# Two-layer transformer forward pass with attention, layer normalisation and feed-forward blocks

A Trainium2 kernel in raw Bass, and a series of changes to it. Each change is traced through the code, then its result is given.

Each layer runs in phases: layer normalisation with query, key and value projections, then attention, then output projection with feed-forward, while the activations stay in `X` in SBUF. The attention phase walks 16 groups of eight steps: the tensor engine makes score tiles for the next group, shifted transposed scores for the current one and the weighted sum over `v_group`, while the scalar engine takes exponentials into `probs`. The vector engine finds row maxima and normalises, the Pool splits maxima into three bf16 parts, copies values, masks the causal diagonal and prepares weights, and the sync engine moves rows by DMA. Every engine has its own instruction stream, and counting semaphores such as `st_tile`, `exp_done`, `pv_done`, `v_ready` and `max_copied` order the streams. Outside attention, `three_pass` forms a matrix product from high and low parts in three matmuls.

## The inputs

The reference program's inputs, by name, type and shape:

~~~text
L0_attn_x: float32 [4, 512, 512]
L0_attn_attn_qkvw: float32 [512, 1536]
L0_attn_attn_qkvb: float32 [1536]
L0_attn_attn_ow: float32 [512, 512]
L0_attn_attn_ob: float32 [512]
L0_ffn_q_scales: float32 [512, 16]
L0_ffn_q_vals: int32 [512, 16, 32]
L0_ffn_bias: float32 [512]
L1_attn_wq: float32 [512, 512]
L1_attn_wk: float32 [512, 512]
L1_attn_wv: float32 [512, 512]
L1_attn_wo: float32 [512, 512]
L1_ffn_k0: bool [512, 512]
L1_ffn_s0: float32 []
L1_ffn_k1: bool [512, 512]
L1_ffn_s1: float32 []
L1_ffn_k2: bool [512, 512]
L1_ffn_s2: float32 []
~~~

## The kernel

This version passes the check below. Parts that the changes do not touch are left out, as marked.

~~~python
from contextlib import ExitStack
import numpy as np
import concourse.bass as bass
from concourse import mybir
B, T, C = 4, 512, 512
HEADS = 32
HD = C // HEADS
P = 128
KT = C // P
QT = T // P
TILES = B * QT
GROUPS = B * KT
GH = P // HD
QH = 4
PARTS = 3
NEG = -1e30
SCALE = HD ** -0.5
EPS = 1e-5
EXC = round(C * 0.8)
INH = 0.8 / (1.0 - 0.8)
BLOCKS = ((0, 3), (3, 2), (5, 1))
QK_ROWS = HD * 6
MAX_ROWS = QK_ROWS + PARTS
ALU = mybir.AluOpType
ACT = mybir.ActivationFunctionType
# ... lines 26 to 30 left out
AX_X = mybir.AxisListType.X
IDENT, MASK = 0, P
COS, SIN, NSIN = 2 * P, 2 * P + QT, 2 * P + 2 * QT
SGN_MUL, SGN_ADD = 2 * P + 3 * QT, 2 * P + 3 * QT + KT
CONSTS = 2 * P + 3 * QT + 2 * KT
def table_of_constants():
    c = np.zeros((P, CONSTS), np.float32)
    r = np.arange(P)
    c[:, IDENT:IDENT + P] = np.eye(P)
    c[:, MASK:MASK + P] = np.where(r[None, :] > r[:, None], NEG, 0.0)
    pos = np.arange(T, dtype=np.float32).reshape(QT, P).T
    c[:, COS:COS + QT] = np.cos(pos)
    c[:, SIN:SIN + QT] = np.sin(pos)
    c[:, NSIN:NSIN + QT] = -np.sin(pos)
    w = np.where(np.arange(C) < EXC, 1.0, -INH).astype(np.float32).reshape(KT, P).T
    c[:, SGN_MUL:SGN_MUL + KT] = 2.0 * w
    c[:, SGN_ADD:SGN_ADD + KT] = -w
    return c
def wait(eng, sem, value):
    if not (isinstance(value, int) and value <= 0):
        eng.wait_ge(sem, value)
def gated_wait(eng, gate, sem, value):
    eng.wait_ge(sem, value)
    eng.memset(gate[:, :], 0.0)
class Memory:
    def __init__(self, nc, ctx, tag, side="left"):
        self.nc, self.ctx, self.tag, self.side, self.sems = nc, ctx, tag, side, []
    def sb(self, name, shape, dt=F32):
        return self.ctx.enter_context(self.nc.sbuf_tensor(f"{self.tag}_{name}", shape, dt, side=self.side))
    def bank(self, name):
        return self.ctx.enter_context(self.nc.psum_tensor(f"{self.tag}_{name}", [P, 512], F32))
    def sem(self, name):
        s = self.ctx.enter_context(self.nc.semaphore(f"{self.tag}_{name}"))
        self.sems.append(s)
        return s
    def clear_sems(self):
        with self.nc.Block() as block:
            @block.sync
            def _(sp):
                for s in self.sems:
                    sp.sem_clear(s)
def three_pass(pe, out, lhs_hi, lhs_lo, rhs_hi, rhs_lo, first, last):
    pe.matmul(out, lhs_hi, rhs_hi, start=first, stop=False)
    pe.matmul(out, lhs_hi, rhs_lo, start=False, stop=False)
    return pe.matmul(out, lhs_lo, rhs_hi, start=False, stop=last)
def over_batches(eng, tile):
    for qt in range(QT):
        tile(0, qt, True, True)
# ... lines 79 to 83 left out
def before(b, kt):
    return (b, kt - 1) if kt else (b - 1, QT - 1)
class QkvWeights:
    def __init__(self, nc, stack, layer, side):
        m = Memory(nc, stack, f"qkv{layer}", side)
        self.hi = m.sb("w_hi", [P, 3, KT, C], F32R)
        self.lo = m.sb("w_lo", [P, 3, KT, C], F32R)
def pre_phase(nc, layer, io, X, V, parts_dram, parts_out, const, weights):
# ... lines 92 to 94 left out
    with ExitStack() as ctx:
# ... lines 96 to 130 left out
        def xtile(j):
            return X[:, bass.ds(j * C, C)]
        def vslice(b, kt):
            return V[:, bass.ds(b * (QT * C), QT * C)].rearrange("p (g k c) -> p g k c", g=KT, k=QT)[:, :, kt, :]
        with nc.Block() as block:
            @block.sync
            def _(sp):
                if not rope:
                    def load_x(j):
                        wait(sp, x_in, 16 * j)
                        sp.dma_start(xtile(j), x_dram[j // QT][:, j % QT, :]).then_inc(x_in, 16)
                    def load_weights(n):
                        if n == 2:
                            sp.wait_ge(w_lo_done, KT)
                        sp.dma_start(w_raw[:, n % 2, :, :], w_dram[:, :, n * C:(n + 1) * C]).then_inc(w_in[n % 2], 16)
# ... lines 146 to 166 left out
            def _(act):
                def ln_std(j, par):
                    act.wait_ge(ln_step, 3 * j + 2)
                    act.activation(std[:, par, :], mean_var[:, par, 1:2], ACT.Sqrt, bias=eps[:, 0:1])\
                       .then_inc(std_done, 1)
                def x_high(j, par):
                    act.wait_ge(xT_done, j + 1)
                    act.activation(xT_hi[:, par, :], xT_bank[:, :], ACT.Copy).then_inc(xh_done, 1)
                def turn(j, kt, n):
                    if rope:
                        act.wait_ge(mm_done[n], j + 1)
                        act.activation(turned[:, n, :], out_bank[n][:, :], ACT.Copy,
                                       scale=const[:, COS + kt:COS + kt + 1]).then_inc(turn_done[n], 1)
                def split(b, kt, n):
# ... lines 181 to 183 left out
                    if kt % 2 == 0:
                        wait(act, parts_out[pair], 96 * b)
                    act.activation(parts[:, pair, n, 0, :, at:at + P],
                                   qkT_bank[n][:, :].rearrange("p (g t) -> p g t", g=KT), ACT.Copy)\
# ... lines 188 to 223 left out
            def _(dve):
                dve.memset(eps[:, :], EPS).then_inc(eps_set, 1)
                def ln(j, par):
                    if layer == 0:
                        gated_wait(dve, gate, x_in, 16 * j + 16)
                    dve.bn_stats(stats[:, par, :], xtile(j)).then_inc(ln_step, 1)
                    gated_wait(dve, gate, ln_step, 3 * j + 1)
                    dve.bn_aggr(mean_var[:, par, :], stats[:, par, :]).then_inc(ln_step, 1)
                    dve.wait_ge(std_done, j + 1)
                    dve.reciprocal(rstd[:, par, :], std[:, par, :]).then_inc(ln_step, 1)
                    dve.wait_ge(ln_step, 3 * j + 3)
                    wait(dve, xT_done, j - 1)
                    dve.tensor_scalar(xn[:, par, :], xtile(j), mean_var[:, par, 0:1], rstd[:, par, 0:1],
                                      ALU.subtract, ALU.mult).then_inc(xn_done, 1)
                def x_low(j, par):
                    dve.wait_ge(xh_done, j + 1)
                    dve.tensor_tensor(xT_lo[:, par, :], xT_bank[:, :], xT_hi[:, par, :], ALU.subtract)\
                       .then_inc(xl_done, 1)
                def evacuate(b, kt, n):
# ... lines 243 to 252 left out
                    else:
# ... lines 254 to 259 left out
                        dve.scalar_tensor_tensor(o[:, 1, :], x[:, 0, :], const[:, SIN + kt:SIN + kt + 1],
                                                 t[:, 1, :], ALU.mult, ALU.add).then_inc(ev_done[n], 1)
                def split(b, kt, n):
                    j = 4 * b + kt
# ... lines 264 to 302 left out
            def _(pe):
                ident = const[:, IDENT:IDENT + P]
                def x_transpose(j, par):
                    pe.wait_ge(xn_done, j + 1)
                    wait(pe, xl_done, j)
                    for k in range(KT):
                        t = pe.transpose(xT_bank[:, k * P:(k + 1) * P], xn[:, par, k * P:(k + 1) * P], ident)
                    t.then_inc(xT_done, 1)
                def project(j, par, n):
                    wait(pe, ev_done[n], j)
                    for k in range(KT):
                        if not rope and isinstance(j, int) and j == 0:
# ... lines 315 to 319 left out
                def qk_transpose(j, par, n):
                    pe.wait_ge(ev_done[n], j + 1)
                    wait(pe, r_done[n], j)
                    for g in range(KT):
                        t = pe.transpose(qkT_bank[n][:, g * P:(g + 1) * P], qk[:, n, par, g * P:(g + 1) * P], ident)
                    t.then_inc(qkT_done[n], 1)
# ... lines 326 to 343 left out
def split_by_pool(pool, hi, lo, raw, step, n):
    pool.tensor_scalar(hi, raw, 1.0, None, ALU.mult).then_inc(step, 1)
    pool.wait_ge(step, n + 1)
    pool.tensor_tensor(lo, raw, hi, ALU.subtract).then_inc(step, 1)
    pool.wait_ge(step, n + 2)
def token_tile(heads, b, qt):
    return heads[:, bass.ds(b * (QT * C), QT * C)].rearrange("p (g q c) -> p g q c", g=KT, q=QT)[:, :, qt, :]
class Post0Weights:
    def __init__(self, nc, stack):
        m = Memory(nc, stack, "post0w")
        self.hi = m.sb("w_hi", [P, 2, KT, C], F32R)
        self.lo = m.sb("w_lo", [P, 2, KT, C], F32R)
        self.bias = m.sb("bias", [P, 2, C])
        self.a_tile = m.sb("a_tile", [P, 2, C])
    def stage(self, m):
        self.raw = m.sb("w_raw", [P, 2, KT, C])
        self.codes = m.sb("codes", [P, KT, C], I32)
        self.scales = m.sb("scales", [P, KT, C])
        self.w_in = [m.sem(f"w_in{i}") for i in range(3)]
        self.step, self.bias_added = m.sem("w_step"), m.sem("bias_added")
# ... lines 364 to 373 left out
    def prepare(self, pool, t, s, const):
        if (t, s) == (0, 0):
            pool.wait_ge(self.w_in[0], 16)
            split_by_pool(pool, self.hi[:, 0, :, :], self.lo[:, 0, :, :], self.raw[:, 0, :, :], self.step, 0)
            pool.wait_ge(self.w_in[2], 32)
        if (t, s) == (1, 0):
            pool.wait_ge(self.w_in[1], 16 * 17)
            pool.tensor_scalar(self.raw[:, 1, :, :], self.codes[:, :, :], -128.0, None, ALU.add).then_inc(self.step, 1)
            pool.wait_ge(self.step, 3)
            pool.tensor_tensor(self.raw[:, 1, :, :], self.raw[:, 1, :, :], self.scales[:, :, :], ALU.mult)\
                .then_inc(self.step, 1)
            pool.wait_ge(self.step, 4)
        if (t, s) == (2, 0):
            split_by_pool(pool, self.hi[:, 1, :, :], self.lo[:, 1, :, :], self.raw[:, 1, :, :], self.step, 4)
    def add_bias(self, pool, t, X):
        x = X[:, bass.ds(t * C, C)]
        pool.tensor_tensor(x, x, self.bias[:, 0, :], ALU.add)
class Post1Weights:
    def __init__(self, nc, stack):
        m = Memory(nc, stack, "post1w")
        self.hi = m.sb("w_hi", [P, KT, C], F32R)
        self.lo = m.sb("w_lo", [P, KT, C], F32R)
        self.signs = m.sb("signs", [P, 3, KT, C], F32R)
        self.s_in = m.sb("s_in", [P, 3])
        self.s2x = m.sb("s2x", [P, 3])
        self.a_tile = m.sb("a_tile", [P, 2, C])
    def stage(self, m):
        self.raw = m.sb("w_raw", [P, KT, C])
        self.bits = m.sb("bits", [P, 3, KT, C], U8)
        self.w_in = [m.sem(f"w_in{i}") for i in range(2)]
        self.step = m.sem("w_step")
# ... lines 405 to 410 left out
    def prepare(self, pool, t, s, const):
        if t == 0 and s >= KT:
            k = s - KT
            pool.wait_ge(self.w_in[0], 16)
            split_by_pool(pool, self.hi[:, k, :], self.lo[:, k, :], self.raw[:, k, :], self.step, 2 * k)
        if t == 1 and s == 0:
            pool.wait_ge(self.w_in[1], 96)
            pool.tensor_scalar(self.s2x[:, :], self.s_in[:, :], 2.0, None, ALU.mult)
        if t == 1 or (t == 2 and s < KT):
            n, k = 2 * (t - 1) + s // KT, s % KT
            mul = const[:, SGN_MUL + k:SGN_MUL + k + 1] if n else 2.0
            add = const[:, SGN_ADD + k:SGN_ADD + k + 1] if n else -1.0
            pool.tensor_scalar(self.signs[:, n, k, :], self.bits[:, n, k, :], mul, add, ALU.mult, ALU.add)
def attention_phase(nc, layer, io, X, heads, parts_dram, parts_out, const, post):
    causal = layer == 1
    STEPS = 2 * QT
    SPAN = 1 if causal else 2
    with ExitStack() as stack:
        m = Memory(nc, stack, f"att{layer}", "right")
        q_rows = m.sb("q_rows", [P, 4, QH, T], BF16)
        k_rows = m.sb("k_rows", [P, 4, QH, T], BF16)
        v_group = m.sb("v_group", [P, 2, QT, GH, 2 * HD])
        probs = m.sb("probs", [P, 2, QH, T])
        row_max = m.sb("row_max", [P, 2, QT, QH])
        max_rest = m.sb("max_rest", [P, QT, QH])
        zeros = m.sb("zeros", [P, QT, QH])
        gate = m.sb("gate", [P, STEPS])
        max_parts = m.sb("max_parts", [P, QT, PARTS, QH], BF16)
        max_rows = m.sb("max_rows", [PARTS * QH, 2, T], BF16)
        sums = m.sb("sums", [P, QT, QH])
        o_rows = m.sb("o_rows", [P, T])
        identb = m.sb("identb", [P, P], BF16)
        maskb = m.sb("maskb", [P, P], BF16)
        if causal:
            s_wide, s_narrow, s_both = m.bank("s_3"), m.bank("s_1"), m.bank("s_0_2")
            s_bank = [s_both[:, 3 * P:], s_narrow[:, 0:2 * P], s_both[:, 0:3 * P], s_wide[:, :]]
        else:
            s_banks = stack.enter_context(nc.psum_tensor(f"att{layer}_s", [P, QT, 512], F32))
            s_bank = [s_banks[:, qt, :] for qt in range(QT)]
        S_ORDER = (0, 2, 1, 3) if causal else (0, 1, 2, 3)
        def with_bank(i):
            return max(i + 1, 2) if causal else i - i % SPAN + SPAN
        ST_BANKS = 3 if causal else 2
        st_bank = [m.bank(f"st{i}") for i in range(ST_BANKS)]
        o_bank = m.bank("o")
# ... lines 456 to 466 left out
        QK_DMAS = 12
        def st_use(s, h):
            slot = 4 * (s % 2) + h
            last = max(i for i in range(slot - 8, slot) if i % 8 % ST_BANKS == slot % ST_BANKS)
            return st_bank[slot % ST_BANKS], slot - last
        def loads(t, par):
            return 8 * QK_DMAS * (t - par) + 16 * QK_DMAS
        post.stage(m)
        a_in = m.sem("a_in")
        with nc.Block() as block:
            def over_groups(eng, group, head, tail):
                for t in range(head):
                    group(t, t % 2)
                pairs = (GROUPS - head - tail) // 2
                with eng.Fori(0, pairs) as i:
                    group(2 * i + head, head % 2)
                    group(2 * i + head + 1, (head + 1) % 2)
                for t in range(head + 2 * pairs, GROUPS):
                    group(t, t % 2)
            @block.sync
            def _(sp):
                def load(t, par, quad):
                    buf = 2 * par + quad
                    for k_part, (at, count) in enumerate(BLOCKS):
                        for rows, n in ((q_rows, 0), (k_rows, 1)):
                            for i in range(count):
                                src = parts_dram[bass.ds(t, 1), n, k_part if n else i, quad * 64:quad * 64 + 64, :]
                                sp.dma_start(rows[(at + i) * HD:(at + i + 1) * HD, buf, :, :],
                                             src.rearrange("o (h d) t -> d (o h) t", d=HD)).then_inc(qk_in[buf], 16)
                def place_max(v, par, quad):
                    sp.wait_ge(max_copied, v + 1)
                    for part in range(PARTS):
                        sp.dma_start(q_rows[QK_ROWS + part:QK_ROWS + part + 1, 2 * par + quad, :, :],
                                     max_rows[part * QH:(part + 1) * QH, quad, :]).then_inc(max_in[quad], 16)
                def group(t, par):
                    static = isinstance(t, int)
                    place_max(2 * t + 1, par, 1)
                    if not static or t + 2 < GROUPS:
                        sp.wait_ge(st_tile, 16 * (2 * t + 1))
                        load(t + 2, par, 0)
                    if not static or t + 1 < GROUPS:
                        place_max(2 * t + 2, 1 - par, 0)
                    if not static or t + 2 < GROUPS:
                        sp.wait_ge(st_tile, 16 * (2 * t + 2))
                        load(t + 2, par, 1)
# ... lines 512 to 525 left out
            def _(pool):
                for par in range(2):
                    pool.memset(v_group[:, par, :, :, :], 1.0).then_inc(ones_set, 1)
                for buf in range(4):
                    pool.wait_ge(ones_set, 2 + buf)
                    pool.memset(k_rows[QK_ROWS:MAX_ROWS, buf, :, :], -1.0).then_inc(ones_set, 1)
                pool.wait_ge(ones_set, 6)
                pool.memset(zeros[:, :, :], 0.0).then_inc(ones_set, 1)
                pool.wait_ge(ones_set, 7)
                def max_split(v, quad):
                    pool.wait_ge(s_max, 16 * (v + 1))
                    wait(pool, maxT_done, v)
                    pool.tensor_tensor(max_parts[:, :, 0, :], row_max[:, quad, :, :], zeros[:, :, :], ALU.add)\
                        .then_inc(part_step, 1)
                    pool.wait_ge(part_step, 3 * v + 1)
                    pool.tensor_tensor(max_rest[:, :, :], row_max[:, quad, :, :], max_parts[:, :, 0, :], ALU.subtract)\
                        .then_inc(part_step, 1)
                    pool.wait_ge(part_step, 3 * v + 2)
                    pool.tensor_tensor(max_parts[:, :, 1, :], max_rest[:, :, :], zeros[:, :, :], ALU.add)\
                        .then_inc(part_step, 1)
                    pool.wait_ge(part_step, 3 * v + 3)
                    pool.tensor_tensor(max_parts[:, :, 2, :], max_rest[:, :, :], max_parts[:, :, 1, :], ALU.subtract)\
                        .then_inc(parts_ready, 1)
                def copy_values(t, par, k):
                    src = heads[:, bass.ds(t * C, C)].rearrange("p (k h d) -> p k h d", k=QT, h=GH)
                    pool.tensor_copy(v_group[:, par, k, :, 0:HD], src[:, k, :, :]).then_inc(v_ready, 1)
                def group(t, par):
                    for s in range(STEPS):
                        if causal:
                            pool.wait_ge(exp_done, 4 * STEPS * t + 4 * s + 4)
                            pool.tensor_tensor(gate[:, s:s + 1], zeros[:, 0, 0:1], zeros[:, 0, 1:2], ALU.add)
                            q0 = s % QT * P
                            diagonal = probs[:, s % 2, :, q0:q0 + P]
                            pool.affine_select(diagonal, diagonal, [[0, QH], [1, P]], ALU.is_ge, 0.0, base=0,
                                               channel_multiplier=-1).then_inc(masked, 1)
                        if isinstance(t, int) and t < 3:
                            post.prepare(pool, t, s, const)
                        if not causal and s == QT:
                            post.add_bias(pool, t, X)
                        if 1 < s < 2 + QT and (not isinstance(t, int) or t + 1 < GROUPS):
                            wait(pool, pv_done, STEPS * t)
                            copy_values(t + 1, 1 - par, s - 2)
                        if s % QH == QH - 1 and (not isinstance(t, int) or t + 1 < GROUPS):
                            max_split(2 * t + 2 + s // QH, s // QH)
                for k in range(QT):
                    copy_values(0, 0, k)
                max_split(0, 0)
                max_split(1, 1)
                over_groups(pool, group, 3, 1)
            @block.vector
            def _(dve):
                dve.tensor_copy(identb[:, :], const[:, IDENT:IDENT + P]).then_inc(consts_set, 1)
                dve.tensor_copy(maskb[:, :], const[:, MASK:MASK + P]).then_inc(consts_set, 1)
                def head_max(v, quad, h):
                    for i in range(0, QT, SPAN):
                        qt = S_ORDER[i]
                        dve.wait_ge(s_tile, 16 * v + 4 * h + with_bank(i))
                        src = s_bank[qt] if causal else s_banks[:, qt:qt + SPAN, :]
                        dve.reduce_max(row_max[:, quad, qt:qt + SPAN, h:h + 1], src, AX_X)\
                           .then_inc(s_max, SPAN)
                def normalize(v, t, quad):
                    dve.wait_ge(oT_done, v + 1)
                    o = t_bank[:, :].rearrange("p (q h d) -> p q h d", q=QT, h=QH)
                    dve.reciprocal(sums[:, :, :], o[:, :, :, HD]).then_inc(sums_done, 1)
                    dve.wait_ge(sums_done, v + 1)
                    dst = heads[:, bass.ds(t * C, C)].rearrange("p (q c) -> p q c", q=QT)
                    dst = dst[:, :, quad * 64:quad * 64 + 64].rearrange("p q (h d) -> p q h d", h=QH)
                    inv = sums[:, :, :].unsqueeze(3).to_broadcast([P, QT, QH, HD])
                    dve.tensor_tensor(dst, o[:, :, :, 0:HD], inv, ALU.mult).then_inc(ctx_done, 1)
                def group(t, par):
                    static = isinstance(t, int)
                    for s in range(STEPS):
                        if not static or t + 1 < GROUPS:
                            head_max(2 * t + 2 + s // QH, s // QH, s % QH)
                        if s == 2 and not (static and t == 0):
                            normalize(2 * t - 1, t - 1, 1)
                        if s == 6:
                            normalize(2 * t, t, 0)
                for s in range(STEPS):
                    head_max(s // QH, s // QH, s % QH)
                over_groups(dve, group, 1, 1)
                normalize(2 * GROUPS - 1, GROUPS - 1, 1)
            @block.scalar
            def _(act):
                def copy_max(v, quad):
                    act.wait_ge(maxT_done, v + 1)
                    act.activation(max_rows[:, quad, :], t_half[0:PARTS * QH, 0:T], ACT.Copy).then_inc(max_copied, 1)
                def copy_out(v, step):
                    act.wait_ge(pv_done, step + 1)
                    act.activation(o_rows[:, :], o_bank[:, :], ACT.Copy).then_inc(o_copied, 1)
                def group(t, par):
                    first = isinstance(t, int) and t == 0
                    last = isinstance(t, int) and t + 1 == GROUPS
                    for s in range(STEPS):
                        k = s % QT
                        q0 = k * P if causal else 0
                        for h in range(QH):
                            act.wait_ge(st_tile, 4 * STEPS * t + 4 * s + h + 1)
                            act.activation(probs[:, s % 2, h, q0:T], st_use(s, h)[0][:, q0:T], ACT.Exp, scale=SCALE)\
                               .then_inc(exp_done, 1)
                            if s == 1 and h == 0 and not first:
                                copy_out(2 * t - 1, STEPS * t - 1)
                            if s == 1 and h == 1:
                                copy_max(2 * t + 1, 1)
                            if s == 5 and h == 0:
                                copy_out(2 * t, STEPS * t + 3)
                            if s == 5 and h == 1 and not last:
                                copy_max(2 * t + 2, 0)
                copy_max(0, 0)
                over_groups(act, group, 1, 1)
                copy_out(2 * GROUPS - 1, STEPS * GROUPS - 1)
            @block.tensor
            def _(pe):
                pe.wait_ge(consts_set, 2)
                def score_tile(v, buf, h, i):
                    qt = S_ORDER[i]
                    n = (qt + 1) * P if causal else T
                    wait(pe, s_max, 16 * v + 4 * h - QT + with_bank(i))
                    mm = pe.matmul(s_bank[qt], q_rows[0:QK_ROWS, buf, h, qt * P:(qt + 1) * P],
                                   k_rows[0:QK_ROWS, buf, h, 0:n], start=True, stop=not causal)
                    if causal:
                        mm = pe.matmul(s_bank[qt][:, n - P:n], identb[:, :], maskb[:, :], start=False, stop=True)
                    mm.then_inc(s_tile, 1)
                def shifted_tile(t, s, buf, h):
                    k = s % QT
                    q0 = k * P if causal else 0
                    bank, back = st_use(s, h)
                    wait(pe, exp_done, 4 * STEPS * t + 4 * s + h - back + 1)
                    mm = pe.matmul(bank[:, q0:T], k_rows[0:MAX_ROWS, buf, h, k * P:(k + 1) * P],
                                   q_rows[0:MAX_ROWS, buf, h, q0:T], start=True, stop=True)
                    mm.then_inc(st_tile, 1)
                def weigh(t, par, s):
                    k = s % QT
                    q0 = k * P if causal else 0
                    step = STEPS * t + s
                    if k == 0:
                        wait(pe, o_copied, 2 * t + s // QT)
                        pe.wait_ge(v_ready, QT * (t + 1))
                    if causal:
                        pe.wait_ge(masked, step + 1)
                    else:
                        pe.wait_ge(exp_done, 4 * step + 4)
                    for h in range(QH):
                        mm = pe.matmul(o_bank[32 * h:32 * h + 32, q0:T], v_group[:, par, k, s // QT * QH + h, :],
                                       probs[:, s % 2, h, q0:T], start=(k == 0), stop=(k == QT - 1))
                    mm.then_inc(pv_done, 1)
                def max_transpose(v):
                    pe.wait_ge(parts_ready, v + 1)
                    wait(pe, max_copied, v)
                    wait(pe, ctx_done, v - 2)
                    for qt in range(QT):
                        t = pe.transpose(t_half[0:PARTS * QH, qt * P:(qt + 1) * P],
                                         max_parts[:, qt, :, :], identb[:, :])
                    t.then_inc(maxT_done, 1)
                def out_transpose(v, maxima):
                    pe.wait_ge(o_copied, v + 1)
                    pe.wait_ge(max_copied, maxima)
                    wait(pe, ctx_done, v)
                    for qt in range(QT):
                        t = pe.transpose(t_bank[:, qt * P:(qt + 1) * P], o_rows[:, qt * P:(qt + 1) * P],
                                         const[:, IDENT:IDENT + P])
                    t.then_inc(oT_done, 1)
                def group(t, par):
                    first = isinstance(t, int) and t == 0
                    last = isinstance(t, int) and t + 1 == GROUPS
                    for s in range(STEPS):
                        quad = s // QT
                        if s % QT == 0:
                            if not last:
                                pe.wait_ge(qk_in[2 * (1 - par) + quad], loads(t + 1, 1 - par))
                            pe.wait_ge(max_in[quad], 16 * PARTS * (t + 1))
                        for h in range(ST_BANKS):
                            shifted_tile(t, s, 2 * par + quad, h)
                        if not last:
                            for i in range(QT):
                                score_tile(2 * t + 2 + quad, 2 * (1 - par) + quad, s % QT, i)
                        for h in range(ST_BANKS, QH):
                            shifted_tile(t, s, 2 * par + quad, h)
                        if s > 0:
                            weigh(t, par, s - 1)
                        elif not first:
                            weigh(t - 1, 1 - par, STEPS - 1)
                        if s == 0:
                            max_transpose(2 * t + 1)
                        if s == 2 and not first:
                            out_transpose(2 * t - 1, 2 * t + 2)
                        if s == 4 and not last:
                            max_transpose(2 * t + 2)
                        if s == 6:
                            out_transpose(2 * t, 2 * t + 2 if last else 2 * t + 3)
                for quad in range(2):
                    pe.wait_ge(qk_in[quad], loads(0, 0))
                    for h in range(QH):
                        for i in range(QT):
                            score_tile(quad, quad, h, i)
                pe.wait_ge(ones_set, 6)
                max_transpose(0)
                over_groups(pe, group, 1, 1)
                weigh(GROUPS - 1, 1, STEPS - 1)
                out_transpose(2 * GROUPS - 1, 2 * GROUPS)
        m.clear_sems()
def fetch_outputs(sp, heads, a_tile, b, qt, a_in, aT_done):
    j = QT * b + qt
    wait(sp, aT_done, j - 1)
    sp.dma_start(a_tile[:, qt % 2, :].rearrange("p (g c) -> p g c", g=KT), token_tile(heads, b, qt))\
      .then_inc(a_in[qt % 2], 16)
def outputs_in(b, qt):
    return 16 * (b * (QT // 2) + qt // 2)
def low_part(dve, out, bank, high):
    return dve.tensor_tensor(out, bank, high, ALU.subtract)
def post0_phase(nc, io, X, heads, const, weights, qkv):
    w_hi, w_lo, bias, a_tile = weights.hi, weights.lo, weights.bias, weights.a_tile
    with ExitStack() as stack:
# ... lines 739 to 761 left out
        def xtile(j):
            return X[:, bass.ds(j * C, C)]
        with nc.Block() as block:
            @block.sync
            def _(sp):
                def load_next(n):
                    wait(sp, next_split, 2 * n - 2)
                    name = ("L1_attn_wq", "L1_attn_wk", "L1_attn_wv")[n]
                    sp.dma_start(next_raw[:, n % 2, :, :], io[name].rearrange("(k p) n -> p k n", p=P)).then_inc(next_in, 16)
                def tile(b, qt, one, two):
                    if two:
                        fetch_outputs(sp, heads, a_tile, b + (qt + 2) // QT, (qt + 2) % QT, a_in, aT_done)
                    if isinstance(b, int) and b == B - 1 and qt == 0:
                        load_next(2)
# ... lines 776 to 779 left out
            def _(pool):
                def next_high(n):
                    pool.wait_ge(next_in, 16 * (n + 1))
                    pool.tensor_scalar(qkv.hi[:, n, :, :], next_raw[:, n % 2, :, :], 1.0, None, ALU.mult)\
                        .then_inc(next_split, 1)
                def next_low(n):
                    pool.wait_ge(next_split, 2 * n + 1)
                    pool.tensor_tensor(qkv.lo[:, n, :, :], next_raw[:, n % 2, :, :], qkv.hi[:, n, :, :], ALU.subtract)\
                        .then_inc(next_split, 1)
                def tile(b, qt, one, two):
                    j = QT * b + qt
                    pool.wait_ge(xn_done, j + 1)
                    pool.tensor_tensor(xtile(j), xtile(j), bias[:, 1, :], ALU.add).then_inc(bias_added, 1)
                    if isinstance(b, int) and b == 0:
                        if qt == 1:
# ... lines 795 to 809 left out
                def high(out, bank, ready, j, done):
                    act.wait_ge(ready, j + 1)
                    act.activation(out, bank, ACT.Copy).then_inc(done, 1)
                def a_high(j, par):
                    high(aT_hi[:, par, :], aT_bank[:, :], aT_done, j, ah_done)
                def ln_std(j):
                    act.wait_ge(ln_step, 3 * j + 2)
                    act.activation(std[:, :], mean_var[:, 1:2], ACT.Sqrt, bias=eps[:, 0:1]).then_inc(std_done, 1)
# ... lines 818 to 830 left out
            def _(dve):
                dve.memset(eps[:, :], EPS).then_inc(eps_set, 1)
                def a_low(j, par):
                    dve.wait_ge(ah_done, j + 1)
                    low_part(dve, aT_lo[:, par, :], aT_bank[:, :], aT_hi[:, par, :]).then_inc(al_done, 1)
                def attended(j, par):
                    dve.wait_ge(o_done, j + 1)
                    dve.tensor_tensor(xtile(j), o_bank[par][:, :], xtile(j), ALU.add).then_inc(o_read, 1)
                    gated_wait(dve, gate, o_read, j + 1)
                    dve.bn_stats(stats[:, :], xtile(j)).then_inc(ln_step, 1)
                    gated_wait(dve, gate, ln_step, 3 * j + 1)
                    dve.bn_aggr(mean_var[:, :], stats[:, :]).then_inc(ln_step, 1)
                def normalized(j, par):
                    dve.wait_ge(std_done, j + 1)
                    dve.reciprocal(rstd[:, :], std[:, :]).then_inc(ln_step, 1)
                    dve.wait_ge(ln_step, 3 * j + 3)
                    wait(dve, xT_done, j - 1)
                    dve.tensor_scalar(xn[:, par, :], xtile(j), mean_var[:, 0:1], rstd[:, 0:1],
                                      ALU.subtract, ALU.mult).then_inc(xn_done, 1)
                def final(j, par):
                    dve.wait_ge(bias_added, j + 1)
                    dve.wait_ge(f_done, j + 1)
                    dve.tensor_tensor(xtile(j), f_bank[par][:, :], xtile(j), ALU.add).then_inc(x_final, 1)
                def tile(b, qt, one, two):
                    j, par = QT * b + qt, qt % 2
# ... lines 856 to 872 left out
            def _(pe):
                ident = const[:, IDENT:IDENT + P]
                def a_transpose(b, qt):
                    wait(pe, al_done, QT * b + qt)
                    wait(pe, a_in[qt % 2], outputs_in(b, qt))
                    for g in range(KT):
                        t = pe.transpose(aT_bank[:, g * P:(g + 1) * P], a_tile[:, qt % 2, g * P:(g + 1) * P], ident)
                    t.then_inc(aT_done, 1)
                def x_transpose(j, par):
                    pe.wait_ge(xn_done, j + 1)
                    wait(pe, xl_done, j)
                    for k in range(KT):
                        t = pe.transpose(xT_bank[:, k * P:(k + 1) * P], xn[:, par, k * P:(k + 1) * P], ident)
                    t.then_inc(xT_done, 1)
                def product(bank, hi, lo, w, done):
                    for k in range(KT):
                        mm = three_pass(pe, bank[:, :], hi[:, k * P:(k + 1) * P], lo[:, k * P:(k + 1) * P],
                                        w_hi[:, w, k, :], w_lo[:, w, k, :], k == 0, k == KT - 1)
                    mm.then_inc(done, 1)
                def attended(j, par):
                    pe.wait_ge(al_done, j + 1)
                    wait(pe, o_read, j - 1)
                    product(o_bank[par], aT_hi[:, par, :], aT_lo[:, par, :], 0, o_done)
                def dequantized(j, par):
                    pe.wait_ge(xl_done, j + 1)
                    wait(pe, x_final, j - 1)
                    product(f_bank[par], xT_hi[:, par, :], xT_lo[:, par, :], 1, f_done)
                def tile(b, qt, one, two):
# ... lines 901 to 914 left out
def post1_phase(nc, X, heads, const, out, weights):
    a_tile, signs, s_in, s2x = weights.a_tile, weights.signs, weights.s_in, weights.s2x
    with ExitStack() as stack:
# ... lines 918 to 942 left out
        BANKS = 3 * QT
        def xtile(j):
            return X[:, bass.ds(j * C, C)]
        with nc.Block() as block:
            def over(eng, batch):
                batch(0, True)
                with eng.Fori(1, B - 1) as b:
                    batch(b, True)
                batch(B - 1, False)
# ... lines 952 to 955 left out
                def batch(b, more):
                    if more:
                        for qt in range(QT):
                            fetch_outputs(sp, heads, a_tile, b + 1, qt, a_in, aT_done)
# ... lines 960 to 962 left out
                def batch(b, more):
                    for qt in range(QT):
                        pool.wait_ge(x_final, QT * b + qt + 1)
                        pool.dma_start(out[bass.ds(b, 1), qt * P:(qt + 1) * P, :].rearrange("o p c -> (o p) c"),
                                       xtile(QT * b + qt)).then_inc(x_out, 16)
# ... lines 968 to 970 left out
            def _(act):
                def a_high(j, par):
                    act.wait_ge(aT_done, j + 1)
                    act.activation(aT_hi[:, par, :], aT_bank[:, :], ACT.Copy).then_inc(ah_done, 1)
                def ln_std(j):
                    act.wait_ge(ln_step, 3 * j + 2)
                    act.activation(std[:, :], mean_var[:, 1:2], ACT.Sqrt, bias=eps[:, 0:1]).then_inc(std_done, 1)
                def layer_high(b, n, features):
                    for k in features:
                        use = 2 * KT * b + KT * n + k
                        act.wait_ge(h_done, BANKS * b + KT * n + k + 1)
                        wait(act, hl_done, use - KT + 1)
                        act.activation(relu[:, k, :], h_bank[k % 2][:, :], ACT.Relu, scale=s2x[:, n:n + 1])\
                           .then_inc(relu_done, 1)
# ... lines 985 to 1020 left out
            def _(dve):
                dve.memset(eps[:, :], EPS).then_inc(eps_set, 1)
                def a_low(j, par):
                    dve.wait_ge(ah_done, j + 1)
                    low_part(dve, aT_lo[:, par, :], aT_bank[:, :], aT_hi[:, par, :]).then_inc(al_done, 1)
                def attended(j, par):
                    dve.wait_ge(o_done, j + 1)
                    dve.tensor_tensor(xtile(j), o_bank[par % 2][:, :], xtile(j), ALU.add).then_inc(o_read, 1)
                    gated_wait(dve, gate, o_read, j + 1)
                    dve.bn_stats(stats[:, :], xtile(j)).then_inc(ln_step, 1)
                    gated_wait(dve, gate, ln_step, 3 * j + 1)
                    dve.bn_aggr(mean_var[:, :], stats[:, :]).then_inc(ln_step, 1)
                def normalized(j, par):
# ... lines 1034 to 1038 left out
                def layer_low(b, n, features):
                    for k in features:
                        dve.wait_ge(hh_done, 2 * KT * b + KT * n + k + 1)
                        low_part(dve, act_lo[:, n + 1, k, :], relu[:, k, :], act_hi[:, n + 1, k, :])\
                            .then_inc(hl_done, 1)
                def batch(b, more):
# ... lines 1045 to 1070 left out
                    for qt in range(QT):
                        dve.wait_ge(h_done, BANKS * b + 2 * KT + qt + 1)
                        dve.scalar_tensor_tensor(xtile(QT * b + qt), h_bank[qt % 2][:, :], s_in[:, 2:3],
                                                 xtile(QT * b + qt), ALU.mult, ALU.add).then_inc(x_final, 1)
                a_low(0, 0)
                a_low(1, 1)
# ... lines 1077 to 1083 left out
            def _(pe):
                ident = const[:, IDENT:IDENT + P]
                def a_transpose(b, qt):
                    wait(pe, al_done, QT * b + qt)
                    wait(pe, a_in[qt % 2], outputs_in(b, qt))
                    for g in range(KT):
                        t = pe.transpose(aT_bank[:, g * P:(g + 1) * P], a_tile[:, qt % 2, g * P:(g + 1) * P], ident)
                    t.then_inc(aT_done, 1)
                def attended(j, par):
                    pe.wait_ge(al_done, j + 1)
                    wait(pe, o_read, j - 1)
                    for k in range(KT):
                        mm = three_pass(pe, o_bank[par][:, :], aT_hi[:, par, k * P:(k + 1) * P],
# ... lines 1097 to 1099 left out
                def bank_free(b, use):
                    if use < 2:
                        wait(pe, x_final, QT * b - 1 + use)
                    elif use < 2 * KT + 2:
                        pe.wait_ge(relu_done, 2 * KT * b + use - 1)
# ... lines 1105 to 1127 left out
                def turn(b):
                    for qt in range(QT):
                        pe.wait_ge(xn_done, QT * b + qt + 1)
                        wait(pe, xl_done, QT * b + qt - 1)
                        for k in range(KT):
                            t = pe.transpose(xT_bank[qt % 2][:, k * P:(k + 1) * P], xn[:, qt, k * P:(k + 1) * P], ident)
# ... lines 1134 to 1162 left out
def build(nc, io, out, phases=6):
    parts_dram = [nc.dram_tensor(f"qk_parts{i}", [GROUPS, 2, PARTS, P, T], BF16, kind="Internal").ap() for i in range(2)]
    with ExitStack() as ctx:
        m = Memory(nc, ctx, "main")
        X = m.sb("x", [P, TILES * C])
# ... lines 1168 to 1188 left out
TURNED = ("L0_ffn_q_scales", "L0_ffn_q_vals", "L1_attn_wq", "L1_attn_wk", "L1_attn_wv")
ROWS = ("L0_attn_attn_qkvb", "L0_attn_attn_ob", "L0_ffn_bias", "L1_ffn_s0", "L1_ffn_s1", "L1_ffn_s2")
# ... lines 1191 to 1203 left out
def kernel(**inputs):
# ... lines 1205 to 1208 left out
    io = {name: nc.dram_tensor(f"in_{name}", a.shape, mybir.dt.from_np(a.dtype), kind="ExternalInput").ap()
          for name, a in arrays.items()}
    out = nc.dram_tensor("out", (B, T, C), F32, kind="ExternalOutput").ap()
# ... lines 1212 to 1215 left out
~~~

## The check

Each version is built for the chip and then run in the instruction-level simulator with its race detector on. The run must end, and the outputs must be finite and agree with the reference within bounds. A version can fail by a data race (a PSUM bank conflict among them), a semaphore race, a deadlock, NaN or inf, wrong values, a read of memory that it has not written, or a refusal by the build. The simulator fills memory that was never written with NaN and refuses most reads of bytes that still belong to an earlier tile.

## Change 1, to the kernel above

~~~diff
--- before.py
+++ after.py
@@ -49,9 +49,9 @@
 def wait(eng, sem, value):
     if not (isinstance(value, int) and value <= 0):
         eng.wait_ge(sem, value)
-def gated_wait(eng, gate, sem, value):
-    eng.wait_ge(sem, value)
-    eng.memset(gate[:, :], 0.0)
+def gated_wait(dve, gate, sem, value):
+    dve.wait_ge(sem, value)
+    dve.memset(gate[:, :], 0.0)
 class Memory:
     def __init__(self, nc, ctx, tag, side="left"):
         self.nc, self.ctx, self.tag, self.side, self.sems = nc, ctx, tag, side, []
@@ -625,11 +625,11 @@
                                .then_inc(exp_done, 1)
                             if s == 1 and h == 0 and not first:
                                 copy_out(2 * t - 1, STEPS * t - 1)
-                            if s == 1 and h == 1:
+                            if s == 2 and h == 0:
                                 copy_max(2 * t + 1, 1)
                             if s == 5 and h == 0:
                                 copy_out(2 * t, STEPS * t + 3)
-                            if s == 5 and h == 1 and not last:
+                            if s == 6 and h == 0 and not last:
                                 copy_max(2 * t + 2, 0)
                 copy_max(0, 0)
                 over_groups(act, group, 1, 1)
@@ -705,11 +705,11 @@
                             weigh(t, par, s - 1)
                         elif not first:
                             weigh(t - 1, 1 - par, STEPS - 1)
-                        if s == 0:
+                        if s == 1:
                             max_transpose(2 * t + 1)
                         if s == 2 and not first:
                             out_transpose(2 * t - 1, 2 * t + 2)
-                        if s == 4 and not last:
+                        if s == 5 and not last:
                             max_transpose(2 * t + 2)
                         if s == 6:
                             out_transpose(2 * t, 2 * t + 2 if last else 2 * t + 3)
~~~

This change renames a parameter of `gated_wait` to `dve` and moves both `max_transpose` calls of a group one step later on the tensor engine and both `copy_max` calls one step later on the scalar engine. Two things are to be checked: whether `out_transpose` can still reach its `max_copied` count without a circular wait, and whether `place_max` still delivers `max_in` before the steps that wait for it.

`out_transpose(2 * t - 1, 2 * t + 2)` at tensor step 2 waits for `max_copied` at 2t + 2. One `copy_max(0, 0)` and two calls per group make `copy_max(2 * t + 1, 1)` the call that reaches it. That call stands behind exponential (2, 0), which needs `st_tile` at 32t + 9, and needs `maxT_done` at 2t + 2. The tensor engine issues that tile and, at step 1, that transpose before `out_transpose`. With two banks, head 3 of step 2 needs exponential 32t + 10, behind the copy, but the copy needs no tile after 32t + 9 and no transpose after that of step 1. At step 6 the count 2t + 3 rests on tile 32t + 25 and the transpose of step 5, both issued earlier. No wait closes a circle.

`place_max(2 * t + 1, par, 1)` is the (t + 1)-th to add 48 to `max_in[1]`, matching `16 * PARTS * (t + 1)` at step 4, and its copy leaves scalar step 2. `place_max(2 * t + 2, 1 - par, 0)` first passes at most `st_tile` 32t + 16, reached at tensor step 3, then uses the copy of scalar step 6; its reader is step 0 of group t + 1. The renamed parameter is passed by position.

Verdict: it passes the check.

Result: the version passed the check.

## Change 2, on top of change 1

~~~diff
--- before.py
+++ after.py
@@ -546,14 +546,15 @@
                     pool.wait_ge(part_step, 3 * v + 3)
                     pool.tensor_tensor(max_parts[:, :, 2, :], max_rest[:, :, :], max_parts[:, :, 1, :], ALU.subtract)\
                         .then_inc(parts_ready, 1)
-                def copy_values(t, par, k):
+                def group(t, par):
+                    wait(pool, pv_done, STEPS * (t - 1))
                     src = heads[:, bass.ds(t * C, C)].rearrange("p (k h d) -> p k h d", k=QT, h=GH)
-                    pool.tensor_copy(v_group[:, par, k, :, 0:HD], src[:, k, :, :]).then_inc(v_ready, 1)
-                def group(t, par):
+                    for k in range(QT):
+                        copy = pool.tensor_copy(v_group[:, par, k, :, 0:HD], src[:, k, :, :])
+                    copy.then_inc(v_ready, 1)
                     for s in range(STEPS):
                         if causal:
                             pool.wait_ge(exp_done, 4 * STEPS * t + 4 * s + 4)
-                            pool.tensor_tensor(gate[:, s:s + 1], zeros[:, 0, 0:1], zeros[:, 0, 1:2], ALU.add)
                             q0 = s % QT * P
                             diagonal = probs[:, s % 2, :, q0:q0 + P]
                             pool.affine_select(diagonal, diagonal, [[0, QH], [1, P]], ALU.is_ge, 0.0, base=0,
@@ -562,13 +563,8 @@
                             post.prepare(pool, t, s, const)
                         if not causal and s == QT:
                             post.add_bias(pool, t, X)
-                        if 1 < s < 2 + QT and (not isinstance(t, int) or t + 1 < GROUPS):
-                            wait(pool, pv_done, STEPS * t)
-                            copy_values(t + 1, 1 - par, s - 2)
                         if s % QH == QH - 1 and (not isinstance(t, int) or t + 1 < GROUPS):
                             max_split(2 * t + 2 + s // QH, s // QH)
-                for k in range(QT):
-                    copy_values(0, 0, k)
                 max_split(0, 0)
                 max_split(1, 1)
                 over_groups(pool, group, 3, 1)
@@ -660,7 +656,7 @@
                     step = STEPS * t + s
                     if k == 0:
                         wait(pe, o_copied, 2 * t + s // QT)
-                        pe.wait_ge(v_ready, QT * (t + 1))
+                        pe.wait_ge(v_ready, t + 1)
                     if causal:
                         pe.wait_ge(masked, step + 1)
                     else:
~~~

This change copies all four value blocks at the head of their own group with one `v_ready` increment, and drops the `gate` instruction before `affine_select`. Two things are to be checked: whether `pv_done` at `STEPS * (t - 1)` covers every earlier read of the `v_group` half being overwritten, and whether `v_ready` at `t + 1` implies that all four copies have landed.

Half `par` of `v_group` was last read by the eight `weigh` calls of group t - 2. Each increments `pv_done` once, on its last matmul, and matmuls complete in program order. The count 8(t - 1) therefore covers groups 0 to t - 2. For t = 0 and 1 the wait is skipped, and the half holds only the memset that `ones_set` already covered. The last of those calls runs at tensor step 0 of group t - 1, so the wait is always reached.

The increment sits on the fourth `tensor_copy` only. The Trainium skill, page "GPSIMD Engine Reference", says that a core starts the next instruction after finishing its share of the one before, and that completion needs reads and writes done on all eight cores. So `v_ready` at t + 1 means four landed copies for every group up to t. The Pool gets there once `max_split(2t + 1, 1)` passes, which needs no tensor step of group t or later. `normalize` overwrites the values of group t in `heads` behind `oT_done`, hence behind `weigh` of that group and its `v_ready` wait.

With the `gate` write gone, the wait for `exp_done` at 32t + 4s + 4 stands directly before `affine_select`.

Verdict: it passes the check.

Result: the version passed the check.

## Change 3, on top of change 2

~~~diff
--- before.py
+++ after.py
@@ -434,7 +434,6 @@
         row_max = m.sb("row_max", [P, 2, QT, QH])
         max_rest = m.sb("max_rest", [P, QT, QH])
         zeros = m.sb("zeros", [P, QT, QH])
-        gate = m.sb("gate", [P, STEPS])
         max_parts = m.sb("max_parts", [P, QT, PARTS, QH], BF16)
         max_rows = m.sb("max_rows", [PARTS * QH, 2, T], BF16)
         sums = m.sb("sums", [P, QT, QH])
@@ -552,6 +551,8 @@
                     for k in range(QT):
                         copy = pool.tensor_copy(v_group[:, par, k, :, 0:HD], src[:, k, :, :])
                     copy.then_inc(v_ready, 1)
+                    if not causal:
+                        post.add_bias(pool, t, X)
                     for s in range(STEPS):
                         if causal:
                             pool.wait_ge(exp_done, 4 * STEPS * t + 4 * s + 4)
@@ -561,8 +562,6 @@
                                                channel_multiplier=-1).then_inc(masked, 1)
                         if isinstance(t, int) and t < 3:
                             post.prepare(pool, t, s, const)
-                        if not causal and s == QT:
-                            post.add_bias(pool, t, X)
                         if s % QH == QH - 1 and (not isinstance(t, int) or t + 1 < GROUPS):
                             max_split(2 * t + 2 + s // QH, s // QH)
                 max_split(0, 0)
~~~

This change removes the `gate` allocation and moves `add_bias` from the middle of the step loop to the head of each group, after the value copies. Two things are to be checked: whether the load of `bias` has been waited for before the first `add_bias` reads it, and whether no instruction in `attention_phase` still uses `gate`.

The Pool enters `group(0, 0)` after `max_split(0, 0)` and `max_split(1, 1)`, whose waits are on `s_max`, `maxT_done` and `part_step`. At the head of group 0 the `pv_done` value is -8, so `wait` issues nothing. Four `tensor_copy` instructions follow, and then `post.add_bias(pool, t, X)` reads `self.bias[:, 0, :]`. The waits on weight loads come from `prepare`: `self.w_in[0]` at 16 and `self.w_in[2]` at 32 stand in its (0, 0) branch, and `self.w_in[1]` in its (1, 0) branch. `prepare` is called inside `for s in range(STEPS)`, which now starts after `add_bias`. In the version it starts from, the call at `s == QT` came after both (0, 0) waits. Here none of the three semaphores in `self.w_in` has been waited for when tile 0 of `X` is updated, so the first read of `bias` can meet bytes that its DMA has not filled and that still belong to an earlier phase's tile.

As for `gate`, the version it starts from had already dropped the Pool addition into it, so its allocation served nothing. The run ends at the first `add_bias`, on its read of `bias`.

Verdict: it reads memory that it has not written, or goes out of bounds.

Result: the version read memory that it had not written, or went out of bounds.

~~~text
RuntimeError: Attempt to read data for sbuf tensor post0w_bias (id: 28) accessed memory that's potentially conflicting with
  - pre0_xT_lo (line 59, 
~~~

## Change 4, to the kernel above

~~~diff
--- before.py
+++ after.py
@@ -434,7 +434,7 @@
         row_max = m.sb("row_max", [P, 2, QT, QH])
         max_rest = m.sb("max_rest", [P, QT, QH])
         zeros = m.sb("zeros", [P, QT, QH])
-        gate = m.sb("gate", [P, STEPS])
+        gate = m.sb("gate", [P, 1])
         max_parts = m.sb("max_parts", [P, QT, PARTS, QH], BF16)
         max_rows = m.sb("max_rows", [PARTS * QH, 2, T], BF16)
         sums = m.sb("sums", [P, QT, QH])
@@ -553,7 +553,7 @@
                     for s in range(STEPS):
                         if causal:
                             pool.wait_ge(exp_done, 4 * STEPS * t + 4 * s + 4)
-                            pool.tensor_tensor(gate[:, s:s + 1], zeros[:, 0, 0:1], zeros[:, 0, 1:2], ALU.add)
+                            pool.tensor_tensor(gate[:, :], zeros[:, 0, 0:1], zeros[:, 0, 1:2], ALU.add)
                             q0 = s % QT * P
                             diagonal = probs[:, s % 2, :, q0:q0 + P]
                             pool.affine_select(diagonal, diagonal, [[0, QH], [1, P]], ALU.is_ge, 0.0, base=0,
~~~

This change shrinks the attention `gate` from `STEPS` columns to one, so that the Pool instruction after each `exp_done` wait writes the same column at every step. Two things are to be checked: whether successive Pool writes to that `gate` column are ordered as the race detector requires, and whether `affine_select` still runs only after all four exponentials of its step are in `probs`.

In the causal layer the Pool writes `gate[:, :]` at step 0 of group 0 and again at step 1. The first write has no increment; the `affine_select` behind it raises `masked` to 1. That count is awaited by `weigh(0, 0, 0)` at tensor step 1. The second write waits for `exp_done` at 8, hence for the exponentials of step 1, hence for `st_tile` at 8. The tensor engine issues the four shifted tiles of step 1 before that `weigh`, so this chain never passes through `masked`. The latest Pool work it proves is `max_split(1, 1)`, through `parts_ready` at `max_transpose(1)` in step 0. Two writes of one column, one step apart instead of eight, are unordered: a write-after-write race.

`affine_select` is sound: the wait at 32t + 4s + 4 still precedes it on the Pool, and ScalarE's strict FIFO makes that count all four exponentials. On a chip the race would do no harm: both writes store 0.0, and the Trainium skill, page "GPSIMD Engine Reference", gives each core the same partitions in every instruction, one instruction after another. The detector still refuses it.

Verdict: it fails with a data race.

Result: the version failed with a data race.

~~~text
RaceCondition: Single-core race (core 0)
WRITE(att1_gate) without proper synchronization with prior op WRITE(att1_gate) which is Pool instruction #268, but this WRITE is only synchronized with Pool instructions through #267.
Prior Instruction I-7359 :  PL TensorTensor wait:S[att1_exp_done]>=4 out=[dt.float32@att1_gate_set:[[1, 128], [1, 1]]] in=[dt.float32@att1_zeros_set:[[16, 128], [1, 1]], dt.float32@att1_zeros_set+1:[[16, 128], [1, 1]]] op=AluOpType.add 
Current Instruction I-7362 :  PL TensorTensor wait:S[att1_exp_done]>=8 out=[dt.float32@att1_gate_set:[[1, 128], [1, 1]]] in=[dt.float32@att1_zeros_set:[[16, 128], [1, 1]], dt.float32@att1_zeros_set+1:[[16, 128], [1, 1]]] op=AluOpType.add 
~~~

## Change 5, on top of change 2

~~~diff
--- before.py
+++ after.py
@@ -434,7 +434,6 @@
         row_max = m.sb("row_max", [P, 2, QT, QH])
         max_rest = m.sb("max_rest", [P, QT, QH])
         zeros = m.sb("zeros", [P, QT, QH])
-        gate = m.sb("gate", [P, STEPS])
         max_parts = m.sb("max_parts", [P, QT, PARTS, QH], BF16)
         max_rows = m.sb("max_rows", [PARTS * QH, 2, T], BF16)
         sums = m.sb("sums", [P, QT, QH])
@@ -656,7 +655,7 @@
                     step = STEPS * t + s
                     if k == 0:
                         wait(pe, o_copied, 2 * t + s // QT)
-                        pe.wait_ge(v_ready, t + 1)
+                        pe.wait_ge(v_ready, QT * (t + 1))
                     if causal:
                         pe.wait_ge(masked, step + 1)
                     else:
~~~

This change removes the `gate` allocation and makes `weigh` wait for `v_ready` at `QT * (t + 1)` in place of `t + 1`. Two things are to be checked: whether the Pool increments of `v_ready` reach the count that `weigh` waits for in every group, and whether no instruction in `attention_phase` still uses `gate`.

The Pool increments `v_ready` once per group, on the last of four copies: 1 after the head of group 0. `weigh(0, 0, 0)`, at tensor step 1 of group 0, now waits for `QT * (t + 1)` = 4. Before it the tensor engine has issued 8 shifted tiles and, counting the 32 of the prologue, 40 score tiles.

The next increment stands at the head of group 1. To get there the Pool must pass `max_split(2, 0)` at step 3, which waits for `s_max` at 48. The vector engine has raised `s_max` to 40, and its next `head_max` waits for `s_tile` at 32 + 8 + 2 = 42. Those score tiles belong to tensor step 2, behind the waiting `weigh`. The circle is closed: tensor waits for Pool, Pool for vector, vector for tensor. The scalar engine stops too, since exponential (2, 0) needs `st_tile` at 9; `copy_max(1, 1)` lies behind it, so sync waits for `max_copied` at 2.

At the second place, the version it starts from had already dropped the write into `gate`, so its allocation is idle. No stream can move again.

Verdict: it deadlocks.

Result: the version deadlocked.

~~~text
DeadlockException: Deadlock detected!
simulate(): machine quiescent with 17 timeline(s) still parked — deadlock:
  core 0 I-1714: parked on SemWait { wait: SyncWait { sync_type: semaphore, id: 147, ant_name: Some("att0_max_copied"), wait_mode: sem_ge_imm, wait_value: Some(2), wait_reg: None }, receive_overhead_ns: 0 }
  core 0 I-2045: parked on SemWait { wait: SyncWait { sync_type: semaphore, id: 143, ant_name: Some("att0_s_max"), wait_mode: sem_ge_imm, wait_value: Some(48), wait_reg: None }, receive_overhead_ns: 8 }
  core 0 I-2344: parked on SemWait { wait: SyncWait { sync_type: semaphore, id: 142, ant_name: Some("att0_s_tile"), wait_mode: sem_ge_imm, wait_value: Some(42), wait_reg: None }, receive_overhead_ns: 11 }
[cut]
~~~

## Change 6, on top of change 2

~~~diff
--- before.py
+++ after.py
@@ -434,7 +434,6 @@
         row_max = m.sb("row_max", [P, 2, QT, QH])
         max_rest = m.sb("max_rest", [P, QT, QH])
         zeros = m.sb("zeros", [P, QT, QH])
-        gate = m.sb("gate", [P, STEPS])
         max_parts = m.sb("max_parts", [P, QT, PARTS, QH], BF16)
         max_rows = m.sb("max_rows", [PARTS * QH, 2, T], BF16)
         sums = m.sb("sums", [P, QT, QH])
@@ -561,8 +560,6 @@
                                                channel_multiplier=-1).then_inc(masked, 1)
                         if isinstance(t, int) and t < 3:
                             post.prepare(pool, t, s, const)
-                        if not causal and s == QT:
-                            post.add_bias(pool, t, X)
                         if s % QH == QH - 1 and (not isinstance(t, int) or t + 1 < GROUPS):
                             max_split(2 * t + 2 + s // QH, s // QH)
                 max_split(0, 0)
~~~

This change removes the `gate` allocation and the `add_bias` call from the Pool's group loop in `attention_phase`. Two things are to be checked: whether every tile of `X` still receives `bias[:, 0, :]` somewhere before its values are used, and whether no instruction in `attention_phase` still uses `gate`.

`Post0Weights.add_bias` computes `pool.tensor_tensor(x, x, self.bias[:, 0, :], ALU.add)` on the slice of `X` at t * C. In the version it starts from it runs once in each of the 16 groups of the non-causal layer, and `TILES` is also 16, so each tile gets the row exactly once. The diff deletes that call. Had any other line added row 0, the version it starts from would have added it twice, so the deleted call was the place where it entered.

The consumers are in `post0_phase`. `dve.tensor_tensor(xtile(j), o_bank[par][:, :], xtile(j), ALU.add)` adds the attention projection to `X`, and `bn_stats` reads the sum. The Pool's later addition there uses `bias[:, 1, :]`, the other row. Both the residual and the normalised input of the feed-forward block therefore lack one bias term, and layer 1 inherits it.

At the second place, the addition into `gate` was already gone, so removing its allocation costs nothing. `add_bias` carries no increment, so no wait starves: the run ends with finite but wrong numbers.

Verdict: it gives wrong values.

Result: the version gave wrong values.

~~~text
output 0 (4, 512, 512): relative error 1.065e-01 (under 2e-2 is asked for); farthest at (2, 439, 492): -21.850061416625977 for 5.2697649002075195
~~~

## Change 7, on top of change 1

~~~diff
--- before.py
+++ after.py
@@ -434,7 +434,6 @@
         row_max = m.sb("row_max", [P, 2, QT, QH])
         max_rest = m.sb("max_rest", [P, QT, QH])
         zeros = m.sb("zeros", [P, QT, QH])
-        gate = m.sb("gate", [P, STEPS])
         max_parts = m.sb("max_parts", [P, QT, PARTS, QH], BF16)
         max_rows = m.sb("max_rows", [PARTS * QH, 2, T], BF16)
         sums = m.sb("sums", [P, QT, QH])
@@ -553,7 +552,6 @@
                     for s in range(STEPS):
                         if causal:
                             pool.wait_ge(exp_done, 4 * STEPS * t + 4 * s + 4)
-                            pool.tensor_tensor(gate[:, s:s + 1], zeros[:, 0, 0:1], zeros[:, 0, 1:2], ALU.add)
                             q0 = s % QT * P
                             diagonal = probs[:, s % 2, :, q0:q0 + P]
                             pool.affine_select(diagonal, diagonal, [[0, QH], [1, P]], ALU.is_ge, 0.0, base=0,
@@ -629,7 +627,7 @@
                                 copy_max(2 * t + 1, 1)
                             if s == 5 and h == 0:
                                 copy_out(2 * t, STEPS * t + 3)
-                            if s == 6 and h == 0 and not last:
+                            if s == 5 and h == 1 and not last:
                                 copy_max(2 * t + 2, 0)
                 copy_max(0, 0)
                 over_groups(act, group, 1, 1)
~~~

This change removes `gate` and its Pool instruction before `affine_select`, and moves `copy_max(2 * t + 2, 0)` back to step 5 after the second head. Two things are to be checked: whether the tensor engine can reach `max_transpose(2 * t + 2)` using only exponentials issued before that `copy_max`, and whether the `exp_done` wait alone orders `affine_select` after the writes to `probs`.

`copy_max(2 * t + 2, 0)` now stands behind exponential (5, 1), number 32t + 22. At tensor step 5 the shifted tiles use slots 4 to 7. With two banks `back` is 2 and head 3 needs `exp_done` at 32t + 20 + 3 - 2 + 1 = 32t + 22; with three banks `back` is 3 and it needs 32t + 21. `weigh(t, par, 4)` needs the exponentials of step 4 and `o_copied` at 2t + 1, given by `copy_out(2 * t, STEPS * t + 3)` after head 0. `max_transpose(2 * t + 2)` itself needs `parts_ready` at 2t + 3 from Pool step 3, `max_copied` at 2t + 2 from scalar step 2 and `ctx_done` at 2t from vector step 2. All of them precede the copy, so it is reached.

The removed addition read `zeros` and wrote `gate`; neither is part of `probs`. The wait for `exp_done` at 32t + 4s + 4 now stands directly before `affine_select`. Each exponential adds one, and ScalarE's queue is strict FIFO, so that count includes all four writes of step s. `weigh` in turn waits for `masked` at step + 1 before it reads the masked block.

Verdict: it passes the check.

Result: the version passed the check.

## Change 8, on top of change 2

~~~diff
--- before.py
+++ after.py
@@ -434,7 +434,6 @@
         row_max = m.sb("row_max", [P, 2, QT, QH])
         max_rest = m.sb("max_rest", [P, QT, QH])
         zeros = m.sb("zeros", [P, QT, QH])
-        gate = m.sb("gate", [P, STEPS])
         max_parts = m.sb("max_parts", [P, QT, PARTS, QH], BF16)
         max_rows = m.sb("max_rows", [PARTS * QH, 2, T], BF16)
         sums = m.sb("sums", [P, QT, QH])
@@ -561,10 +560,10 @@
                                                channel_multiplier=-1).then_inc(masked, 1)
                         if isinstance(t, int) and t < 3:
                             post.prepare(pool, t, s, const)
-                        if not causal and s == QT:
-                            post.add_bias(pool, t, X)
                         if s % QH == QH - 1 and (not isinstance(t, int) or t + 1 < GROUPS):
                             max_split(2 * t + 2 + s // QH, s // QH)
+                    if not causal:
+                        post.add_bias(pool, t, X)
                 max_split(0, 0)
                 max_split(1, 1)
                 over_groups(pool, group, 3, 1)
~~~

This change removes the `gate` allocation and moves `add_bias` from step `QT` of the Pool's group loop to the end of each group. Two things are to be checked: whether each tile of `X` still receives its bias once, after `bias` is loaded and before `X` is next used, and whether no instruction in `attention_phase` still uses `gate`.

`add_bias(pool, t, X)` touches only the slice of `X` at t * C, and `over_groups(pool, group, 3, 1)` issues t = 0, 1, 2, then six pairs for 3 to 14, then 15. That is 16 calls for 16 tiles, each under `if not causal`. In group 0 the call now follows all eight `prepare` calls. The one at (0, 0) holds the Pool for `self.w_in[0]` at 16 and `self.w_in[2]` at 32, the same two waits that stand ahead of the call at `s == QT` in the version it starts from. Moving later on one in-order stream keeps `bias` loaded.

The attention streams work on `heads`, `probs` and `v_group`; the residual sum `dve.tensor_tensor(xtile(j), o_bank[par][:, :], xtile(j), ALU.add)` belongs to `post0_phase`, which opens its own `nc.Block()`. The call carries no increment, remains in the attention block and adds no wait to the Pool stream.

For the second place, the single Pool addition that wrote `gate[:, s:s + 1]` is absent from the version it starts from. `affine_select` follows its `exp_done` wait directly and names only `probs`, so the allocation can go.

Verdict: it passes the check.

Result: the version passed the check.

## Change 9, on top of change 1

~~~diff
--- before.py
+++ after.py
@@ -434,7 +434,6 @@
         row_max = m.sb("row_max", [P, 2, QT, QH])
         max_rest = m.sb("max_rest", [P, QT, QH])
         zeros = m.sb("zeros", [P, QT, QH])
-        gate = m.sb("gate", [P, STEPS])
         max_parts = m.sb("max_parts", [P, QT, PARTS, QH], BF16)
         max_rows = m.sb("max_rows", [PARTS * QH, 2, T], BF16)
         sums = m.sb("sums", [P, QT, QH])
@@ -553,7 +552,6 @@
                     for s in range(STEPS):
                         if causal:
                             pool.wait_ge(exp_done, 4 * STEPS * t + 4 * s + 4)
-                            pool.tensor_tensor(gate[:, s:s + 1], zeros[:, 0, 0:1], zeros[:, 0, 1:2], ALU.add)
                             q0 = s % QT * P
                             diagonal = probs[:, s % 2, :, q0:q0 + P]
                             pool.affine_select(diagonal, diagonal, [[0, QH], [1, P]], ALU.is_ge, 0.0, base=0,
@@ -709,7 +707,7 @@
                             max_transpose(2 * t + 1)
                         if s == 2 and not first:
                             out_transpose(2 * t - 1, 2 * t + 2)
-                        if s == 5 and not last:
+                        if s == 4 and not last:
                             max_transpose(2 * t + 2)
                         if s == 6:
                             out_transpose(2 * t, 2 * t + 2 if last else 2 * t + 3)
~~~

This change removes `gate` and its Pool instruction before `affine_select`, and moves `max_transpose(2 * t + 2)` from step 5 to step 4 on the tensor engine. Two things are to be checked: whether `parts_ready`, `max_copied` and `ctx_done` can reach the counts that this `max_transpose` needs at step 4, and whether the `exp_done` wait alone orders `affine_select` after the writes to `probs`.

At step 4, `max_transpose(2 * t + 2)` needs `parts_ready` at 2t + 3, from `max_split(2t + 2, 0)` at Pool step 3. That split needs `s_max` at 32t + 48, whose score tiles are issued at tensor steps 0 to 3, and `maxT_done` at 2t + 2 from tensor step 1; in the causal layer it also follows exponential 32t + 16, fed by tensor step 3. `max_copied` at 2t + 2 comes from `copy_max(2 * t + 1, 1)` behind exponential (2, 0). `ctx_done` at 2t comes from `normalize(2 * t - 1, t - 1, 1)`, after `out_transpose` of tensor step 2; for t = 0 it is skipped. None of the three needs tensor work later than step 3. `t_half` then stays intact until `out_transpose` at step 6, which waits for `max_copied` at 2t + 3, or in the last group follows no such transpose.

The dropped addition wrote `gate` and read `zeros`, so it ordered nothing in `probs`. The wait at 32t + 4s + 4 is now directly ahead of `affine_select`, and with ScalarE's strict FIFO it stands for all four exponentials of step s. `masked` then releases `weigh`.

Verdict: it passes the check.

Result: the version passed the check.
